# A change to a kernel

A Trainium2 kernel in raw Bass. Each change is traced through the code before it is run; then its result is given, and at the end why.

## The inputs

From the reference program:

~~~python
kernel_name = 'mk_xattn_ffn_d2_seqx_r4_321b9f'
~~~

The reference program's inputs, by name, type and shape:

~~~text
x: float32 [4, 512, 512]
ctx_2048: float32 [4, 64, 512]
mask_BxS2_bk0: bool [4, 64]
L0_ffn_ln1_w: float32 [512]
L0_ffn_ln2_w: float32 [512]
L0_ffn_kv_d_w: float32 [512, 128]
L0_ffn_q_d_w: float32 [512, 128]
L0_ffn_k_u_w: float32 [128, 256]
L0_ffn_v_u_w: float32 [128, 512]
L0_ffn_q_u_w: float32 [128, 256]
L0_ffn_rope_k_w: float32 [512, 256]
L0_ffn_rope_q_w: float32 [128, 256]
L0_ffn_o_w: float32 [512, 512]
L0_ffn_sh_gate: float32 [512, 256]
L0_ffn_sh_up: float32 [512, 256]
L0_ffn_sh_down: float32 [256, 512]
L0_ffn_r_gate: float32 [7, 512, 256]
L0_ffn_r_up: float32 [7, 512, 256]
L0_ffn_r_down: float32 [7, 256, 512]
L0_ffn_router_w: float32 [512, 7]
L0_ffn_router_b: float32 [7]
L1_ffn_router_w: float32 [32, 512]
L1_ffn_w_gate: float32 [32, 512, 192]
L1_ffn_w_up: float32 [32, 512, 192]
L1_ffn_w_down: float32 [32, 192, 512]
~~~

## The kernel

This version passes the check below. Parts that the changes do not touch are left out, as marked.

~~~python
# ... lines 1 to 7 stand in the diff
TOKENS = BATCH * SEQ
TILES = TOKENS // P
TPB = SEQ // P
DC = D // P
KEYS = 64
HEADS, HD = 16, 32
ROT = HD // 2
LAT = 128
EPS = 1e-5
SPARE = P
BLOCKS = TOKENS // P
RING = 4
# ... lines 20 to 25 stand in the diff
                  ("cos", TPB * ROT), ("sin", TPB * ROT // 2), ("expert", 32), ("offset0", 8),
                  ("offset1", 32), ("token", TILES), ("tile", 2)]:
    CONST[_name] = (_at, _at + _n)
    _at += _n
CONST_COLS = _at
class Moe:
# ... lines 32 to 42 left out
        self.cols = DC * self.up + len(self.fc) * D
# ... lines 44 to 55 left out
    def run(self, ins):
        self.did(ins)
        self.wait()
# ... lines 59 to 66 left out
def build(nc, a, out, stop=None, debug=None):
    ctx = ExitStack()
    def sb(name, shape, dt=F32):
        return ctx.enter_context(nc.sbuf_tensor(name, shape, dt))
    def sem(name):
        return ctx.enter_context(nc.semaphore(name))
    with ctx:
# ... lines 74 to 83 left out
        for moe in (MOE0, MOE1):
            n = moe.name
            dram[n] = {
                "rows": nc.dram_tensor(f"{n}_rows", (TOKENS + SPARE, D), F32, kind="Internal").ap(),
                "sum": nc.dram_tensor(f"{n}_sum", (TOKENS + SPARE, D), F32, kind="Internal").ap(),
                "slots": nc.dram_tensor(f"{n}_slots", (moe.blocks * P, 2), F32, kind="Internal").ap(),
# ... lines 90 to 107 left out
def dump(nc, debug, d, before, moe):
    with nc.semaphore("dumped") as s, nc.Block() as block:
        @block.sync
        def _(sp):
            sp.dma_start(debug[0], d["rows"]).then_inc(s, 16)
            sp.dma_start(debug[1], d["sum"]).then_inc(s, 16)
# ... lines 114 to 119 left out
        "prob": sb(f"{moe.name}_prob", [P, TPB, max(n, 8)]), "logit": sb(f"{moe.name}_logit", [P, TPB, n]),
# ... lines 121 to 127 left out
def choose(nc, steps, r, moe, c, token, before, masked):
# ... lines 129 to 153 left out
    ins.then_inc(masked, 1)
# ... lines 155 to 159 left out
        last = nc.tensor.matmul(o, m["ones"][:, :], before[:, t, :], start=False, stop=True)
# ... lines 161 to 178 left out
def front(nc, a, m, c, dram, s_init):
    ctx = ExitStack()
    with ctx:
        def sb(name, shape, dt=F32):
            return ctx.enter_context(nc.sbuf_tensor(name, shape, dt))
        def sem(name):
            return ctx.enter_context(nc.semaphore(name))
        ps, x, ctx_sb = m["psum"], m["x"], m["ctx"]
        GH = P // HD
        w_kvd, w_qd = sb("w_kvd", [P, DC, LAT]), sb("w_qd", [P, DC, LAT])
        w_kr = sb("w_kr", [P, DC, D // 2])
        w_q = sb("w_q", [LAT, D])
        w_ku, w_vu = sb("w_ku", [LAT, D // 2]), sb("w_vu", [LAT, D])
        w_o = sb("w_o", [P, DC, D])
        w_rt = sb("w_rt", [P, DC, MOE0.routed])
        bias_rt = sb("bias_rt", [P, MOE0.routed])
        ln1, ln2 = sb("ln1", [P, D]), sb("ln2", [P, D])
        ctx_heads = sb("ctx_heads", [P, BATCH, DC, GH * KEYS])
# ... lines 197 to 203 stand in the diff
        y, z = sb("y", [P, TPB, D]), sb("z", [P, TPB, D])
        z_t = sb("z_t", [P, DC, SEQ])
        kv_d, q_d = sb("kv_d", [LAT, SEQ]), sb("q_d", [LAT, SEQ])
        v_sb = sb("v_sb", [P, TPB, D])
        qk = sb("qk", [P, 2, 2 * HEADS, HD])
        rot_a, rot_b = sb("rot_a", [P, 2 * HEADS, ROT]), sb("rot_b", [P, 2 * HEADS, ROT])
        q_t, k_t = sb("q_t", [P, DC, SEQ]), sb("k_t", [P, DC, SEQ])
        neg_top = sb("neg_top", [P, 2, 2])
# ... lines 212 to 224 stand in the diff
        block = ctx.enter_context(nc.Block())
        @block.sync
        def _(sp):
            sp.dma_start(m["const"][:, :], a["const"]).then_inc(S["const"], 16)
            for half in range(2):
# ... lines 230 to 249 left out
            with sp.Fori(0, BATCH) as b:
                sp.wait_ge(S["hn"], TPB * (b + 1))
                sp.dma_start(r0["sum"][bass.ds(b * SEQ, SEQ), :].rearrange("(t p) d -> p t d", p=P), acc[:, :, :]).then_inc(S["rows_out"], 16)
                sp.dma_start(r0["rows"][bass.ds(b * SEQ, SEQ), :].rearrange("(t p) d -> p t d", p=P), hn[:, :, :]).then_inc(S["rows_out"], 16)
                hold(sp, S["rows_out"], 32 * (b + 1), m["passed"]["sp"])
        @block.gpsimd
        def _(pool):
# ... lines 257 to 263 left out
            g.memset(r["prob"][:, :, :], -1.0).then_inc(S["ones_set"], 1)
            pool.wait_ge(S["ones_set"], 1)
            pool.wait_ge(s_init, 96)
            with pool.Fori(0, BATCH) as b:
                own = Steps(pool, S["pool"], b * 4)
                pool.wait_ge(S["eps0"], b + 1)
                g.tensor_tensor(rstd[:, 0:1], var_e[:, 0:1], m["power"][:, 0:1], ALU.pow).then_inc(S["rstd0"], 1)
                pool.wait_ge(S["var1"], b + 1)
                own.run(g.tensor_tensor(rstd[:, :], var_e[:, :], m["power"][:, 0:TPB], ALU.pow))
                own.run(g.tensor_tensor(rms[:, :], rstd[:, :], rstd[:, :], ALU.mult))
                own.run(g.tensor_tensor(rms[:, :], rms[:, :], mv[:, :, 1], ALU.mult))
                own.run(g.tensor_tensor(rms[:, :], rms[:, :], m["eps"][:, :], ALU.add))
                g.tensor_tensor(rms[:, :], rms[:, :], m["power"][:, 0:TPB], ALU.pow).then_inc(S["rstd1"], 1)
                assert own.n == 4
                pool.wait_ge(S["var2"], b + 1)
                g.tensor_tensor(rms[:, :], var_e[:, :], m["power"][:, 0:TPB], ALU.pow).then_inc(S["rms2"], 1)
# ... lines 280 to 296 stand in the diff
                for j in range(2):
                    sc.activation(att0_t[:, 4 * j:4 * j + 4, :].rearrange("p c q -> p (c q)"), ps[:, 4 + j, :], ACT.Copy).then_inc(S["p0_ts"], 1)
                for t in range(TPB):
                    act.wait_ge(S["zt"], b * TPB + t + 1)
                    sc.activation(z_t[:, :, t * P:(t + 1) * P], ps[:, t, :].rearrange("p (c q) -> p c q", q=P), ACT.Copy).then_inc(S["zts"], 1)
                act.wait_ge(S["kvd"], b + 1)
                sc.activation(kv_d[:, :], ps[:, 4, :], ACT.Copy).then_inc(S["kvds"], 1)
                for t in range(TPB):
                    i = t % 2
                    act.wait_ge(S["pp"], b * TPB + t + 1)
                    if t >= 2:
                        act.wait_ge(S["qkt"], b * TPB + t - 1)
                    sc.activation(qk[:, i, :, 0:ROT], ps[:, 2 * i, :].rearrange("p (h e) -> p h e", e=ROT), ACT.Copy).then_inc(S["qkp"], 1)
                    act.wait_ge(S["pv_"], b * TPB + t + 1)
# ... lines 311 to 319 stand in the diff
                        act.wait_ge(S["pt"], b * NS + s - 1)
                    for e in range(2):
# ... lines 322 to 335 stand in the diff
                        act.wait_ge(S["logit"], b * TPB + t - 1)
# ... lines 337 to 343 stand in the diff
            dve.wait_ge(S["const"], 48)
            pre = Steps(dve, S["acts"])
# ... lines 346 to 351 stand in the diff
                for b in range(BATCH):
                    last = v.tensor_copy(ctx_pairs[rows, b, :, half * HD:(half + 1) * HD], pairs[rows, b, :, half, :])
            for b in range(BATCH):
                dve.wait_ge(S["ctxt"], b + 1)
                for g in range(GH):
                    rows = slice(g * HD, (g + 1) * HD)
# ... lines 358 to 363 left out
            with dve.Fori(0, BATCH) as b:
                own = Steps(dve, S["dve"], b * DVE_STEPS, m["passed"]["dve"])
                def stats_of(src, t):
                    own.did(v.bn_stats(stats[:, t, :], src))
                    own.hold()
                    own.did(v.bn_aggr(mv[:, t, :], stats[:, t, :]))
                xq = tile_at(x, b * TPB + TPB - 1)
                stats_of(xq, 0)
# ... lines 372 to 378 stand in the diff
                    own.did(v.tensor_tensor(xt, xt, ps[:, 3, :], ALU.add))
                dve.wait_ge(S["s0"], b + 1)
                s2 = ps[:, 1:3, :].rearrange("p a (h k) -> p (a h) k", k=KEYS)
                own.run(v.scalar_tensor_tensor(att0[:, :, :], s2, HD ** -0.5, c["allowed"].unsqueeze(1).to_broadcast([P, HEADS, KEYS]), ALU.mult, ALU.mult))
                own.run(v.tensor_tensor(att0[:, :, :], att0[:, :, :], c["barred"].unsqueeze(1).to_broadcast([P, HEADS, KEYS]), ALU.add))
                own.run(v.tensor_reduce(top0[:, :], att0[:, :, :], AX.X, ALU.max))
                v.tensor_tensor(att0[:, :, :], att0[:, :, :], top0[:, :].unsqueeze(2).to_broadcast([P, HEADS, KEYS]), ALU.subtract).then_inc(S["shift0"], 1)
                dve.wait_ge(S["e0"], b + 1)
                own.run(v.tensor_reduce(sum0[:, :], att0[:, :, :], AX.X, ALU.add))
                own.run(v.reciprocal(sum0[:, :], sum0[:, :]))
                v.tensor_tensor(att0[:, :, :], att0[:, :, :], sum0[:, :].unsqueeze(2).to_broadcast([P, HEADS, KEYS]), ALU.mult).then_inc(S["p0"], 1)
# ... lines 390 to 395 left out
                v.tensor_scalar(var_e[:, :], mv[:, :, 1], EPS, None, ALU.add).then_inc(S["var1"], 1)
                dve.wait_ge(S["rstd1"], b + 1)
                for t in range(TPB):
                    own.run(v.tensor_scalar(y[:, t, :], tile_at(x, b * TPB + t), mv[:, t, 0:1], rstd[:, t:t + 1], ALU.subtract, ALU.mult))
                    v.scalar_tensor_tensor(z[:, t, :], y[:, t, :], rms[:, t:t + 1], ln1[:, :], ALU.mult, ALU.mult).then_inc(S["z"], 1)
                dve.wait_ge(S["qd"], b + 1)
                v.tensor_copy(q_d[:, :], ps[:, 5, :]).then_inc(S["qds"], 1)
                for t in range(TPB):
# ... lines 404 to 406 left out
                    cos = c["cos"][:, t * ROT:(t + 1) * ROT].unsqueeze(1).to_broadcast([P, 2 * HEADS, ROT])
                    sin = c["sin"][:, t * ROT // 2:(t + 1) * ROT // 2].unsqueeze(1).to_broadcast([P, 2 * HEADS, ROT // 2])
                    own.did(v.tensor_tensor(rot_a[:, :, :], src, cos, ALU.mult))
                    own.did(v.tensor_tensor(rot_b[:, :, 0:ROT // 2], src[:, :, ROT // 2:ROT], sin, ALU.mult))
                    own.did(v.tensor_tensor(rot_b[:, :, ROT // 2:ROT], src[:, :, 0:ROT // 2], sin, ALU.mult))
                    own.wait()
                    if t >= 2:
                        dve.wait_ge(S["qkt"], b * TPB + t - 1)
                    own.did(v.tensor_tensor(qk[:, i, :, ROT:ROT + ROT // 2], rot_a[:, :, 0:ROT // 2], rot_b[:, :, 0:ROT // 2], ALU.subtract))
                    v.tensor_tensor(qk[:, i, :, ROT + ROT // 2:HD], rot_a[:, :, ROT // 2:ROT], rot_b[:, :, ROT // 2:ROT], ALU.add).then_inc(S["qkr"], 1)
# ... lines 417 to 450 stand in the diff
                own.run(v.tensor_tensor(var_e[:, :], mv[:, :, 0], mv[:, :, 0], ALU.mult))
                v.scalar_tensor_tensor(var_e[:, :], var_e[:, :], EPS, mv[:, :, 1], ALU.add, ALU.add).then_inc(S["var2"], 1)
                dve.wait_ge(S["rms2"], b + 1)
                for t in range(TPB):
                    v.scalar_tensor_tensor(hn[:, t, :], h[:, t, :], rms[:, t:t + 1], ln2[:, :], ALU.mult, ALU.mult).then_inc(S["hn"], 1)
                dve.wait_ge(S["logit"], b * TPB + TPB)
                n = MOE0.routed
                v.tensor_tensor(r["logit"][:, :, :], ps[:, 6, 0:TPB * 8].rearrange("p (t e) -> p t e", e=8)[:, :, 0:n],
                                bias_rt[:, :].unsqueeze(1).to_broadcast([P, TPB, n]), ALU.add).then_inc(S["lgs"], 1)
                dve.wait_ge(S["lge"], b + 1)
                own.run(v.tensor_scalar(r["logit"][:, :, :], r["logit"][:, :, :], 1.0, None, ALU.add))
                own.run(v.reciprocal(r["prob"][:, :, 0:n], r["logit"][:, :, :]))
                token = c["token"][:, bass.ds(b * TPB, TPB)]
                choose(nc, own, r, MOE0, c, token, m["before0"], S["masked"])
                dve.wait_ge(S["ranked"], b + 1)
                slots(nc, own, r, MOE0, c, m, m["before0"], 7, c["offset0"][:, 0:n]).then_inc(S["slotted"], 1)
                dve.wait_ge(S["scattered"], 16 * TPB * MOE0.top * (b + 1))
                dve.wait_ge(S["rows_out"], 32 * (b + 1))
                assert own.n == DVE_STEPS, own.n
        @block.tensor
        def _(pe):
            mm, tr = nc.tensor.matmul, nc.tensor.transpose
            ident = c["ident"]
            pe.wait_ge(S["const"], 48)
            for b in range(BATCH):
                for k in range(DC):
                    last = tr(ps[:, b, k * KEYS:(k + 1) * KEYS], ctx_sb[0:KEYS, b, k * P:(k + 1) * P], ident[0:KEYS, 0:KEYS])
# ... lines 478 to 480 left out
            pe.wait_ge(S["weights"], 16 * 12)
            with pe.Fori(0, BATCH) as b:
                def four(bank, src):
                    for k in range(DC):
                        last = tr(ps[:, bank, k * P:(k + 1) * P], src[:, k * P:(k + 1) * P], ident)
# ... lines 486 to 492 stand in the diff
                              ctx_heads[:, bass.ds(b, 1), k, :].rearrange("p a n -> p (a n)"), start=True, stop=True)
                last.then_inc(S["s0"], 1)
                pe.wait_ge(S["p0"], b + 1)
                flat = att0[:, :, :].rearrange("p h k -> p (h k)")
                for j in range(HEADS // 2):
                    last = tr(ps[:, 4 + j // 4, (j % 4) * P:(j % 4 + 1) * P], flat[:, j * P:(j + 1) * P], ident)
                last.then_inc(S["p0_t"], 1)
                pe.wait_ge(S["p0_ts"], 2 * (b + 1))
                for j in range(HEADS // 2):
                    last = mm(ps[:, 6, j * 2 * HD:(j + 1) * 2 * HD], att0_t[:, j, :],
                              ctx_pairs[:, bass.ds(b, 1), j, :].rearrange("p a n -> p (a n)"), start=True, stop=True)
                last.then_inc(S["o0"], 1)
                for t in range(TPB):
                    pe.wait_ge(S["z"], b * TPB + t + 1)
                    four(t, z[:, t, :]).then_inc(S["zt"], 1)
# ... lines 508 to 514 left out
                def project(t):
# ... lines 516 to 519 left out
                    mm(ps[:, 2 * i, 256:512], kv_d[:, q], w_ku[:, :], start=True, stop=True).then_inc(S["pp"], 1)
# ... lines 521 to 524 left out
                    mm(ps[:, 6 + i, :], kv_d[:, q], w_vu[:, :], start=True, stop=True).then_inc(S["pv_"], 1)
                project(0)
                for t in range(TPB):
# ... lines 528 to 531 left out
                    if t >= 1:
                        pe.wait_ge(S["qts"], b * TPB + t)
                        pe.wait_ge(S["kts"], b * TPB + t)
                    flat = qk[:, t % 2, :, :].rearrange("p h e -> p (h e)")
                    four(4, flat[:, 0:D])
                    four(5, flat[:, D:2 * D]).then_inc(S["qkt"], 1)
# ... lines 538 to 546 stand in the diff
                    for e in range(2):
# ... lines 548 to 590 stand in the diff
                    if t >= 2:
                        pe.wait_ge(S["hnts"], b * TPB + t - 1)
                    four(4 + t % 2, hn[:, t, :]).then_inc(S["hnt"], 1)
                    pe.wait_ge(S["hnts"], b * TPB + t + 1)
                    for k in range(DC):
                        last = mm(ps[:, 6, t * 8:t * 8 + MOE0.routed], hn_t[:, t % 2, k, :], w_rt[:, k, :], start=(k == 0), stop=(k == DC - 1))
                    last.then_inc(S["logit"], 1)
                pe.wait_ge(S["masked"], b + 1)
                places(nc, r, MOE0, c, m, m["before0"], 7).then_inc(S["ranked"], 1)
                pe.wait_ge(S["scattered"], 16 * TPB * MOE0.top * (b + 1))
def mixture(nc, a, m, c, d, moe, before, out):
    ctx = ExitStack()
    with ctx:
        def sb(name, shape, dt=F32):
            return ctx.enter_context(nc.sbuf_tensor(f"{moe.name}_{name}", shape, dt))
        def sem(name):
            return ctx.enter_context(nc.semaphore(f"{moe.name}_{name}"))
        ps = m["psum"]
        E, N, G, I = moe.experts, moe.tiles, moe.groups, moe.inner
        full, n_fc = E * BLOCKS, len(moe.fc)
        ident = c["ident"]
# ... lines 612 to 619 left out
        pair_i, pair = sb("pair_i", [P, G], I32), sb("pair", [P, G, 2])
# ... lines 621 to 632 left out
        S = {n: sem(n) for n in ("counted chain tiled blocks flipped tables listed ready copied rt rts up silu "
                                 "hidden ht hts down res added stored").split()}
# ... lines 635 to 642 left out
        def _(sp):
# ... lines 644 to 670 left out
            if out is not None:
                sp.wait_ge(S["added"], 16 * N)
                sp.dma_start(out.rearrange("b s d -> (b s) d"), d["sum"][0:TOKENS, :]).then_inc(S["stored"], 16)
                sp.wait_ge(S["stored"], 16)
        @block_.gpsimd
        def _(pool):
# ... lines 677 to 689 left out
            def tiles(g, last):
                for u in range(GROUP):
# ... lines 692 to 697 left out
                    pool.indirect_dma_start(d["sum"], bass.IndirectOffsetOnAxis(idx[u][:, :], 0), res[u % RESULTS][:, :], None,
                                            compute_op=ALU.add).then_inc(S["added"], 16)
# ... lines 700 to 704 left out
        def _(act):
            sc = nc.scalar
            def flip(t, u):
# ... lines 708 to 710 left out
                sc.activation(rows_t[i][:, :, :].rearrange("p c q -> p (c q)"), ps[:, i, :], ACT.Copy).then_inc(S["rts"], 1)
            def silu(t, u):
# ... lines 713 to 715 left out
                sc.activation(gate[i][:, :], ps[:, 2 + i, 0:I], ACT.Silu).then_inc(S["silu"], 1)
            def tiles(g, last):
                for u in range(GROUP):
# ... lines 719 to 725 left out
                    sc.activation(res[u % RESULTS][:, :], ps[:, 5 + i, :], ACT.Copy, scale=weight[:, bass.ds(t, 1)]).then_inc(S["res"], 1)
# ... lines 727 to 732 left out
        def _(dve):
# ... lines 734 to 754 left out
            v.tensor_scalar(block[:, :], block_f[:, :], float(full), None, ALU.add).then_inc(S["blocks"], 1)
# ... lines 756 to 758 left out
            v.tensor_copy(pair[:, :, 1], begun[:, :]).then_inc(S["tiled"], 1)
# ... lines 760 to 775 left out
            def tiles(g, last):
                for u in range(GROUP):
# ... lines 778 to 780 left out
                    v.tensor_tensor(hid[i][:, :], gate[i][:, :], ps[:, 2 + i, I:2 * I], ALU.mult).then_inc(S["hidden"], 1)
# ... lines 782 to 784 left out
        def _(pe):
            mm, tr = nc.tensor.matmul, nc.tensor.transpose
            mm(ps[:, 0, 0:moe.routed], m["ones"][:, :], before[:, TPB, :], start=True, stop=True).then_inc(S["counted"], 1)
# ... lines 788 to 815 left out
            def tiles(g, last):
                at = load(0, g * GROUP, 0, RING - 1)
                for u in range(GROUP):
# ... lines 819 to 837 left out
                    at = at_next
# ... lines 839 to 842 left out
def middle(nc, a, m, c, dram):
    ctx = ExitStack()
    with ctx:
        def sb(name, shape, dt=F32):
            return ctx.enter_context(nc.sbuf_tensor("m_" + name, shape, dt))
        def sem(name):
            return ctx.enter_context(nc.semaphore("m_" + name))
        ps, x, ctx_sb = m["psum"], m["x"], m["ctx"]
# ... lines 851 to 854 left out
        stats, mv, rstd, var_e = sb("stats", [P, TPB, 6]), sb("mv", [P, TPB, 2]), sb("rstd", [P, TPB]), sb("var_e", [P, TPB])
        xn, xn_t = sb("xn", [P, TPB, D]), sb("xn_t", [P, DC, SEQ])
        att, top, den = sb("att", [P, TPB, KEYS]), sb("top", [P, TPB]), sb("den", [P, TPB])
        att_t = sb("att_t", [KEYS, TPB, P])
        x3, hn, hn_t = sb("x3", [P, TPB, D]), sb("hn", [P, TPB, D]), sb("hn_t", [P, 2, DC, P])
# ... lines 860 to 863 left out
        S = {n: sem(n) for n in names}
# ... lines 865 to 867 left out
        def _(sp):
            sp.dma_start(mask_u8[:, :, :].rearrange("p b k -> p (b k)"), a["mask_BxS2_bk0"].rearrange("b k -> (b k)").partition_broadcast(P)).then_inc(S["mask"], 16)
            for b in range(BATCH):
                sp.dma_start(x[:, b * TPB:(b + 1) * TPB, :], r0["sum"][b * SEQ:(b + 1) * SEQ, :].rearrange("(t p) d -> p t d", p=P)).then_inc(S["x_in"], 16)
            sp.dma_start(w_rt[:, :, :], a["L1_router_t"].rearrange("(c p) n -> p c n", p=P)).then_inc(S["w"], 16)
            with sp.Fori(0, BATCH) as b:
                sp.wait_ge(S["x3"], TPB * (b + 1))
                sp.dma_start(r1["sum"][bass.ds(b * SEQ, SEQ), :].rearrange("(t p) d -> p t d", p=P), x3[:, :, :]).then_inc(S["rows_out"], 16)
                sp.wait_ge(S["hn"], TPB * (b + 1))
                sp.dma_start(r1["rows"][bass.ds(b * SEQ, SEQ), :].rearrange("(t p) d -> p t d", p=P), hn[:, :, :]).then_inc(S["rows_out"], 16)
                hold(sp, S["rows_out"], 32 * (b + 1), m["passed"]["sp"])
        @block.gpsimd
        def _(pool):
            g = nc.gpsimd
            with pool.Fori(0, BATCH) as b:
                pool.wait_ge(S["var"], b + 1)
                g.tensor_tensor(rstd[:, :], var_e[:, :], m["power"][:, 0:TPB], ALU.pow).then_inc(S["rstd"], 1)
                pool.wait_ge(S["var2"], b + 1)
                g.tensor_tensor(rstd[:, :], var_e[:, :], m["power"][:, 0:TPB], ALU.pow).then_inc(S["rstd2"], 1)
                hold(pool, S["slotted"], b + 1, m["passed"]["pool"])
                scatter(pool, r, MOE1, r1["slots"], S["scattered"])
                pool.wait_ge(S["scattered"], 16 * TPB * MOE1.top * (b + 1))
        @block.scalar
        def _(act):
            sc = nc.scalar
            with act.Fori(0, BATCH) as b:
                for t in range(TPB):
                    act.wait_ge(S["xt"], b * TPB + t + 1)
                    sc.activation(xn_t[:, :, t * P:(t + 1) * P], ps[:, t, :].rearrange("p (c q) -> p c q", q=P), ACT.Copy).then_inc(S["xts"], 1)
                act.wait_ge(S["shift"], b + 1)
                sc.activation(att[:, :, :], att[:, :, :], ACT.Exp).then_inc(S["e"], 1)
                act.wait_ge(S["pt"], b + 1)
                sc.activation(att_t[:, :, :].rearrange("p t q -> p (t q)"), ps[0:KEYS, 5, :], ACT.Copy).then_inc(S["pts"], 1)
                for t in range(TPB):
                    act.wait_ge(S["hnt"], b * TPB + t + 1)
                    if t >= 2:
                        act.wait_ge(S["logit"], b * TPB + t - 1)
                    sc.activation(hn_t[:, t % 2, :, :].rearrange("p c q -> p (c q)"), ps[:, t % 2, :], ACT.Copy).then_inc(S["hnts"], 1)
                act.wait_ge(S["lsh"], b + 1)
                sc.activation(r["logit"][:, :, :], r["logit"][:, :, :], ACT.Exp).then_inc(S["le"], 1)
        DVE_STEPS = 51
        @block.vector
        def _(dve):
            v = nc.vector
            pre = Steps(dve, S["masked"])
# ... lines 913 to 918 left out
            with dve.Fori(0, BATCH) as b:
# ... lines 920 to 927 left out
                v.tensor_scalar(var_e[:, :], mv[:, :, 1], EPS, None, ALU.add).then_inc(S["var"], 1)
                dve.wait_ge(S["rstd"], b + 1)
                for t in range(TPB):
                    v.tensor_scalar(xn[:, t, :], tile_at(x, b * TPB + t), mv[:, t, 0:1], rstd[:, t:t + 1], ALU.subtract, ALU.mult).then_inc(S["xn"], 1)
# ... lines 932 to 936 left out
                v.tensor_tensor(att[:, :, :], att[:, :, :], top[:, :].unsqueeze(2).to_broadcast([P, TPB, KEYS]), ALU.subtract).then_inc(S["shift"], 1)
# ... lines 938 to 941 left out
                v.tensor_tensor(att[:, :, :], att[:, :, :], den[:, :].unsqueeze(2).to_broadcast([P, TPB, KEYS]), ALU.mult).then_inc(S["p"], 1)
                for t in range(TPB):
                    dve.wait_ge(S["o"], b * TPB + t + 1)
                    v.tensor_tensor(x3[:, t, :], tile_at(x, b * TPB + t), ps[:, 6 + t % 2, :], ALU.add).then_inc(S["x3"], 1)
# ... lines 946 to 948 left out
                v.tensor_scalar(var_e[:, :], mv[:, :, 1], EPS, None, ALU.add).then_inc(S["var2"], 1)
                dve.wait_ge(S["rstd2"], b + 1)
                for t in range(TPB):
                    v.tensor_scalar(hn[:, t, :], x3[:, t, :], mv[:, t, 0:1], rstd[:, t:t + 1], ALU.subtract, ALU.mult).then_inc(S["hn"], 1)
                dve.wait_ge(S["logit"], TPB * (b + 1))
                lg = ps[:, 2, 0:TPB * N].rearrange("p (t e) -> p t e", e=N)
                own.run(v.tensor_reduce(top_l[:, :], lg, AX.X, ALU.max))
                v.tensor_tensor(r["logit"][:, :, :], lg, top_l[:, :].unsqueeze(2).to_broadcast([P, TPB, N]), ALU.subtract).then_inc(S["lsh"], 1)
                dve.wait_ge(S["le"], b + 1)
                own.run(v.tensor_reduce(sum_l[:, :], r["logit"][:, :, :], AX.X, ALU.add))
                own.run(v.reciprocal(sum_l[:, :], sum_l[:, :]))
                own.run(v.tensor_tensor(r["prob"][:, :, :], r["logit"][:, :, :], sum_l[:, :].unsqueeze(2).to_broadcast([P, TPB, N]), ALU.mult))
                token = c["token"][:, bass.ds(b * TPB, TPB)]
                choose(nc, own, r, MOE1, c, token, m["before1"], S["masked"])
                dve.wait_ge(S["ranked"], b + 1)
                slots(nc, own, r, MOE1, c, m, m["before1"], 3, c["offset1"]).then_inc(S["slotted"], 1)
                dve.wait_ge(S["scattered"], 16 * TPB * MOE1.top * (b + 1))
                dve.wait_ge(S["rows_out"], 32 * (b + 1))
                assert own.n == DVE_STEPS, own.n
        @block.tensor
        def _(pe):
            mm, tr = nc.tensor.matmul, nc.tensor.transpose
            ident = c["ident"]
            pe.wait_ge(S["w"], 16)
            with pe.Fori(0, BATCH) as b:
                def four(bank, src):
                    for k in range(DC):
                        last = tr(ps[:, bank, k * P:(k + 1) * P], src[:, k * P:(k + 1) * P], ident)
                    return last
                for t in range(TPB):
                    pe.wait_ge(S["xn"], b * TPB + t + 1)
                    four(t, xn[:, t, :]).then_inc(S["xt"], 1)
# ... lines 981 to 989 left out
                last.then_inc(S["pt"], 1)
                hold(pe, S["pts"], b + 1, m["passed"]["pe"])
                for t in range(TPB):
                    if t >= 2:
                        hold(pe, S["x3"], b * TPB + t - 1, m["passed"]["pe"])
                    mm(ps[:, 6 + t % 2, :], att_t[:, t, :], tile_at(ctx_sb, b)[0:KEYS, :], start=True, stop=True).then_inc(S["o"], 1)
                for t in range(TPB):
                    pe.wait_ge(S["hn"], b * TPB + t + 1)
                    if t >= 2:
                        pe.wait_ge(S["hnts"], b * TPB + t - 1)
                    four(t % 2, hn[:, t, :]).then_inc(S["hnt"], 1)
                    pe.wait_ge(S["hnts"], b * TPB + t + 1)
                    for k in range(DC):
                        last = mm(ps[:, 2, t * N:(t + 1) * N], hn_t[:, t % 2, k, :], w_rt[:, k, :], start=(k == 0), stop=(k == DC - 1))
                    last.then_inc(S["logit"], 1)
                pe.wait_ge(S["masked"], 3 + b + 1)
                places(nc, r, MOE1, c, m, m["before1"], 3).then_inc(S["ranked"], 1)
                pe.wait_ge(S["scattered"], 16 * TPB * MOE1.top * (b + 1))
# ... lines 1008 to 1051 left out
~~~

## The check

Each version is built for the chip and then run in the instruction-level simulator with its race detector on. The run must end, and the outputs must be finite and agree with the reference within bounds. A version can fail by a data race, a semaphore race, a deadlock, NaN or inf, wrong values, a read of memory that it has not written, or a refusal by the build. The simulator fills memory that was never written with NaN and refuses most reads of bytes that still belong to an earlier tile.

## Change 1, to the kernel above

~~~diff
--- before.py
+++ after.py
@@ -1,7 +1,7 @@
 from contextlib import ExitStack
 import concourse.bass as bass
 from concourse import mybir
-F32, I32, U32, U8 = mybir.dt.float32, mybir.dt.int32, mybir.dt.uint32, mybir.dt.uint8
+F32, BF16, I32, U32, U8 = mybir.dt.float32, mybir.dt.bfloat16, mybir.dt.int32, mybir.dt.uint32, mybir.dt.uint8
 ALU, ACT, AX = mybir.AluOpType, mybir.ActivationFunctionType, mybir.AxisListType
 P = 128
 BATCH, SEQ, D = 4, 512, 512
@@ -20,6 +20,13 @@
 GROUP = 8
 RESULTS = 4
 AHEAD = 4
+QUERY_ORDER = (3, 0, 2, 1)
+STEPS = [(i, hp) for pair in (QUERY_ORDER[0:2], QUERY_ORDER[2:4]) for hp in range(HEADS // 2) for i in pair]
+NS = len(STEPS)
+def tiles_through(s):
+    return sum(hp == HEADS // 2 - 1 for _, hp in STEPS[:max(0, s - 1)])
+def wide_steps(s):
+    return sum(i >= 2 for i, _ in STEPS[:s])
 CONST = {}
 _at = 0
 for _name, _n in [("ident", P), ("earlier", P), ("future", P), ("allowed", KEYS), ("barred", KEYS),
@@ -197,7 +204,6 @@
         ctx_pairs = sb("ctx_pairs", [P, BATCH, HEADS // 2, 2 * HD])
         stats, mv, rstd = sb("stats", [P, TPB, 6]), sb("mv", [P, TPB, 2]), sb("rstd", [P, TPB])
         rms, var_e = sb("rms", [P, TPB]), sb("var_e", [P, TPB])
-        xn, xn_t = sb("xn", [P, D]), sb("xn_t", [P, DC, P])
         att0 = sb("att0", [P, HEADS, KEYS])
         top0, sum0 = sb("top0", [P, HEADS]), sb("sum0", [P, HEADS])
         att0_t = sb("att0_t", [P, HEADS // 2, P])
@@ -212,13 +218,15 @@
         prob = sb("prob", [P, 2, 2, SEQ])
         prob_t = sb("prob_t", [P, 2, 2 * TPB, P])
         den = sb("den", [P, TPB, HEADS])
-        att, att_t = sb("att", [P, TPB, D]), sb("att_t", [P, 2, DC, P])
+        over_den, att_t = sb("over_den", [P, HEADS, HD]), sb("att_t", [P, TPB, DC, P])
+        ident16, future16 = sb("ident16", [P, P], BF16), sb("future16", [P, P], BF16)
         h, acc, hn = v_sb, y, z
+        xn, xn_t = z[:, 0, :], att_t[:, 0]
         hn_t = sb("hn_t", [P, 2, DC, P])
         r = route_memory(sb, MOE0)
         names = ("const x weights ones_set eps0 rstd0 xn0 xn0_t xn0_ts s0 mean0 shift0 e0 p0 p0_t p0_ts o0 var1 "
                  "rstd1 z zt zts kvd qd kvds qds pp pr pv_ qkp qkr vs qkt qts kts st ntop pexp pt pta ptb pv "
-                 "attd hres at ats oproj var2 rms2 hn hnt hnts logit lgs lge masked ranked slotted scattered rows_out "
+                 "rden rdt rdts attd hres oproj var2 rms2 hn hnt hnts logit lgs lge masked ranked slotted scattered rows_out "
                  "dve pool ctxt ctxts acts blocks_set").split()
         S = {n: sem("f_" + n) for n in names}
         r0 = dram["moe0"]
@@ -280,17 +288,18 @@
                 hold(pool, S["slotted"], b + 1, m["passed"]["pool"])
                 scatter(pool, r, MOE0, r0["slots"], S["scattered"])
                 pool.wait_ge(S["scattered"], 16 * TPB * MOE0.top * (b + 1))
-        def prob_t_second(act, sc, b, s, ns):
-            act.wait_ge(S["pt"], b * ns + s + 1)
-            act.wait_ge(S["pv"], b * ns + s - 1)
-            w = (s // (HEADS // 2) + 1) * 2 * P - 512
+        def prob_t_second(act, sc, b, s):
+            act.wait_ge(S["pt"], b * NS + s + 1)
+            if s >= 2:
+                act.wait_ge(S["pv"], b * NS + s - 1)
+            w = (STEPS[s][0] + 1) * 2 * P - 512
             sc.activation(prob_t[:, s % 2, 4:4 + w // P, :].rearrange("p c q -> p (c q)"), ps[:, 5, 0:w], ACT.Copy).then_inc(S["ptb"], 1)
         @block.scalar
         def _(act):
             sc = nc.scalar
             with act.Fori(0, BATCH) as b:
                 act.wait_ge(S["xn0_t"], b + 1)
-                sc.activation(xn_t[:, :, :].rearrange("p c q -> p (c q)"), ps[:, 0, :], ACT.Copy).then_inc(S["xn0_ts"], 1)
+                sc.activation(xn_t.rearrange("p c q -> p (c q)"), ps[:, 0, :], ACT.Copy).then_inc(S["xn0_ts"], 1)
                 act.wait_ge(S["shift0"], b + 1)
                 sc.activation(att0[:, :, :], att0[:, :, :], ACT.Exp).then_inc(S["e0"], 1)
                 act.wait_ge(S["p0_t"], b + 1)
@@ -311,9 +320,7 @@
                     sc.activation(v_sb[:, t, :], ps[:, 6 + i, :], ACT.Copy).then_inc(S["vs"], 1)
                     act.wait_ge(S["qkt"], b * TPB + t + 1)
                     sc.activation(q_t[:, :, t * P:(t + 1) * P], ps[:, 4, :].rearrange("p (c q) -> p c q", q=P), ACT.Copy).then_inc(S["qts"], 1)
-                NS = TPB * HEADS // 2
-                for s in range(NS):
-                    i, hp = s // (HEADS // 2), s % (HEADS // 2)
+                for s, (i, hp) in enumerate(STEPS):
                     n, u = (i + 1) * P, s % 2
                     act.wait_ge(S["ntop"], b * NS + s + 1)
                     if s >= 2:
@@ -322,14 +329,10 @@
                         ins = sc.activation(prob[:, u, e, 0:n], ps[:, 2 * u + e, 0:n], ACT.Exp, bias=neg_top[:, u, e:e + 1],
                                             scale=HD ** -0.5, accum_out=den[:, i, 2 * hp + e:2 * hp + e + 1])
                     ins.then_inc(S["pexp"], 1)
-                    if s >= 1 and (s - 1) // (HEADS // 2) >= 2:
-                        prob_t_second(act, sc, b, s - 1, NS)
-                prob_t_second(act, sc, b, NS - 1, NS)
-                for t in range(TPB):
-                    act.wait_ge(S["at"], b * TPB + t + 1)
-                    if t >= 2:
-                        act.wait_ge(S["oproj"], b * TPB + t - 1)
-                    sc.activation(att_t[:, t % 2, :, :].rearrange("p c q -> p (c q)"), ps[:, t % 2, :], ACT.Copy).then_inc(S["ats"], 1)
+                    if s >= 1 and STEPS[s - 1][0] >= 2:
+                        prob_t_second(act, sc, b, s - 1)
+                if STEPS[NS - 1][0] >= 2:
+                    prob_t_second(act, sc, b, NS - 1)
                 for t in range(TPB):
                     act.wait_ge(S["hnt"], b * TPB + t + 1)
                     if t >= 2:
@@ -337,7 +340,7 @@
                     sc.activation(hn_t[:, t % 2, :, :].rearrange("p c q -> p (c q)"), ps[:, 4 + t % 2, :], ACT.Copy).then_inc(S["hnts"], 1)
                 act.wait_ge(S["lgs"], b + 1)
                 sc.activation(r["logit"][:, :, :], r["logit"][:, :, :], ACT.Exp, scale=-1.0).then_inc(S["lge"], 1)
-        DVE_STEPS = 115
+        DVE_STEPS = 111
         @block.vector
         def _(dve):
             v = nc.vector
@@ -346,6 +349,8 @@
             pre.did(v.memset(ctx_heads[:, :, :, :], 0.0))
             pre.did(v.memset(ctx_pairs[:, :, :, :], 0.0))
             pre.wait()
+            v.tensor_copy(ident16[:, :], c["ident"])
+            v.tensor_copy(future16[:, :], c["future"])
             pairs = ctx_sb[:, :, :].rearrange("p b (j two e) -> p b j two e", two=2, e=HD)
             for half in range(2):
                 rows = slice(half * KEYS, (half + 1) * KEYS)
@@ -372,7 +377,7 @@
                 own.wait()
                 v.tensor_scalar(var_e[:, 0:1], mv[:, 0, 1:2], EPS, None, ALU.add).then_inc(S["eps0"], 1)
                 dve.wait_ge(S["rstd0"], b + 1)
-                v.tensor_scalar(xn[:, :], xq, mv[:, 0, 0:1], rstd[:, 0:1], ALU.subtract, ALU.mult).then_inc(S["xn0"], 1)
+                v.tensor_scalar(xn, xq, mv[:, 0, 0:1], rstd[:, 0:1], ALU.subtract, ALU.mult).then_inc(S["xn0"], 1)
                 dve.wait_ge(S["mean0"], b + 1)
                 for t in range(TPB - 1):
                     xt = tile_at(x, b * TPB + t)
@@ -417,34 +422,42 @@
                     dve.wait_ge(S["qkt"], b * TPB + t + 1)
                     dve.wait_ge(S["qkr"], b * TPB + t + 1)
                     v.tensor_copy(k_t[:, :, t * P:(t + 1) * P], ps[:, 5, :].rearrange("p (c q) -> p c q", q=P)).then_inc(S["kts"], 1)
-                NS = TPB * HEADS // 2
-                for s in range(NS + 1):
+                def denominators(i, s):
+                    dve.wait_ge(S["pexp"], b * NS + s + 1)
+                    if QUERY_ORDER[0] != i:
+                        dve.wait_ge(S["rdt"], b * TPB + QUERY_ORDER.index(i))
+                    v.reciprocal(over_den[:, :, :], den[:, i, :].unsqueeze(2).to_broadcast([P, HEADS, HD])).then_inc(S["rden"], 1)
+                def attended(i, s):
+                    dve.wait_ge(S["rdt"], b * TPB + QUERY_ORDER.index(i) + 1)
+                    v.tensor_copy(att_t[:, i].rearrange("p c q -> p (c q)"), ps[:, 5, :]).then_inc(S["rdts"], 1)
+                    dve.wait_ge(S["pv"], b * NS + s + 1)
+                    dve.wait_ge(S["rdts"], b * TPB + QUERY_ORDER.index(i) + 1)
+                    v.tensor_tensor(att_t[:, i].rearrange("p c q -> p (c q)"), ps[:, 6 + i % 2, :],
+                                    att_t[:, i].rearrange("p c q -> p (c q)"), ALU.mult).then_inc(S["attd"], 1)
+                for s in range(NS + 2):
                     if s < NS:
-                        i, u = s // (HEADS // 2), s % 2
+                        i, u = STEPS[s][0], s % 2
                         n = (i + 1) * P
                         dve.wait_ge(S["st"], b * NS + s + 1)
                         if s >= 2:
                             dve.wait_ge(S["pexp"], b * NS + s - 1)
                         own.run(v.tensor_reduce(neg_top[:, u, :], ps[:, 2 * u:2 * u + 2, 0:n], AX.X, ALU.max))
                         v.tensor_scalar(neg_top[:, u, :], neg_top[:, u, :], -(HD ** -0.5), None, ALU.mult).then_inc(S["ntop"], 1)
-                    if s >= 1:
+                    if 1 <= s <= NS:
                         q = s - 1
-                        w = min(512, (q // (HEADS // 2) + 1) * 2 * P)
+                        w = min(512, (STEPS[q][0] + 1) * 2 * P)
                         dve.wait_ge(S["pt"], b * NS + q + 1)
                         if q >= 2:
                             dve.wait_ge(S["pv"], b * NS + q - 1)
                         v.tensor_copy(prob_t[:, q % 2, 0:w // P, :].rearrange("p c q -> p (c q)"), ps[:, 4, 0:w]).then_inc(S["pta"], 1)
-                        if (q + 1) % (HEADS // 2) == 0:
-                            i = q // (HEADS // 2)
-                            dve.wait_ge(S["pexp"], b * NS + q + 1)
-                            own.run(v.reciprocal(den[:, i, :], den[:, i, :]))
-                            dve.wait_ge(S["pv"], b * NS + q + 1)
-                            v.tensor_tensor(att[:, i, :].rearrange("p (h e) -> p h e", e=HD), ps[:, 6 + i % 2, :].rearrange("p (h e) -> p h e", e=HD),
-                                            den[:, i, :].unsqueeze(2).to_broadcast([P, HEADS, HD]), ALU.mult).then_inc(S["attd"], 1)
-                for t in range(TPB):
-                    dve.wait_ge(S["oproj"], b * TPB + t + 1)
-                    v.tensor_tensor(h[:, t, :], y[:, t, :], ps[:, 2 + t % 2, :], ALU.add).then_inc(S["hres"], 1)
-                    dve.wait_ge(S["hres"], b * TPB + t + 1)
+                    if s >= 2 and STEPS[s - 2][1] == HEADS // 2 - 1:
+                        attended(STEPS[s - 2][0], s - 2)
+                    if 1 <= s <= NS and STEPS[s - 1][1] == HEADS // 2 - 1:
+                        denominators(STEPS[s - 1][0], s - 1)
+                for n, t in enumerate(QUERY_ORDER):
+                    dve.wait_ge(S["oproj"], b * TPB + n + 1)
+                    v.tensor_tensor(h[:, t, :], y[:, t, :], ps[:, n, :], ALU.add).then_inc(S["hres"], 1)
+                    dve.wait_ge(S["hres"], b * TPB + n + 1)
                     own.did(v.tensor_tensor(acc[:, t, :], tile_at(x, b * TPB + t), h[:, t, :], ALU.add))
                     stats_of(h[:, t, :], t)
                 own.wait()
@@ -486,7 +499,7 @@
                     return last
                 mm(ps[:, 3, :], m["mean_w"][:, :], tile_at(ctx_sb, b)[0:KEYS, :], start=True, stop=True).then_inc(S["mean0"], 1)
                 pe.wait_ge(S["xn0"], b + 1)
-                four(0, xn[:, :]).then_inc(S["xn0_t"], 1)
+                four(0, xn).then_inc(S["xn0_t"], 1)
                 pe.wait_ge(S["xn0_ts"], b + 1)
                 for k in range(DC):
                     last = mm(ps[:, 1 + k // 2, (k % 2) * 256:(k % 2) * 256 + 256], xn_t[:, k, :],
@@ -538,9 +551,8 @@
                 pe.wait_ge(S["qts"], TPB * (b + 1))
                 pe.wait_ge(S["kts"], TPB * (b + 1))
                 pe.wait_ge(S["vs"], TPB * (b + 1))
-                NS = TPB * HEADS // 2
                 def scores(s):
-                    i, hp, u = s // (HEADS // 2), s % (HEADS // 2), s % 2
+                    (i, hp), u = STEPS[s], s % 2
                     n = (i + 1) * P
                     if s >= 2:
                         pe.wait_ge(S["pexp"], b * NS + s - 1)
@@ -548,43 +560,50 @@
                         k, g = (2 * hp + e) // GH, (2 * hp + e) % GH
                         rows = slice(g * HD, (g + 1) * HD)
                         mm(ps[:, 2 * u + e, 0:n], q_t[rows, k, i * P:(i + 1) * P], k_t[rows, k, 0:n], start=True, stop=False)
-                        last = mm(ps[:, 2 * u + e, n - P:n], ident, c["future"], start=False, stop=True)
+                        last = mm(ps[:, 2 * u + e, n - P:n], ident16[:, :], future16[:, :], start=False, stop=True)
                     last.then_inc(S["st"], 1)
+                def attend(s):
+                    (i, hp), u = STEPS[s], s % 2
+                    pe.wait_ge(S["pta"], b * NS + s + 1)
+                    if i >= 2:
+                        pe.wait_ge(S["ptb"], b * wide_steps(NS) + wide_steps(s + 1))
+                    if hp == 0 and QUERY_ORDER.index(i) >= 2:
+                        pe.wait_ge(S["attd"], b * TPB + (2 if i % 2 == QUERY_ORDER[1] % 2 else 1))
+                    for j in range(i + 1):
+                        for e in range(2):
+                            k, g = (2 * hp + e) // GH, (2 * hp + e) % GH
+                            cols = slice((2 * hp + e) * HD, (2 * hp + e + 1) * HD)
+                            last = mm(ps[g * HD:(g + 1) * HD, 6 + i % 2, k * P:(k + 1) * P], v_sb[:, j, cols],
+                                      prob_t[:, u, 2 * j + e, :], start=(j == 0), stop=(j == i))
+                    last.then_inc(S["pv"], 1)
+                def denominators(i, s):
+                    n = QUERY_ORDER.index(i)
+                    pe.wait_ge(S["rden"], b * TPB + n + 1)
+                    pe.wait_ge(S["ptb"], b * wide_steps(NS) + wide_steps(s))
+                    if n >= 1:
+                        pe.wait_ge(S["rdts"], b * TPB + n)
+                    four(5, over_den[:, :, :].rearrange("p h e -> p (h e)")).then_inc(S["rdt"], 1)
                 scores(0)
-                for s in range(NS):
-                    i, hp, u = s // (HEADS // 2), s % (HEADS // 2), s % 2
+                for s in range(NS + 2):
                     if s + 1 < NS:
                         scores(s + 1)
-                    pe.wait_ge(S["pexp"], b * NS + s + 1)
-                    if s >= 1:
-                        pe.wait_ge(S["pta"], b * NS + s)
-                        if (s - 1) // (HEADS // 2) >= 2:
-                            pe.wait_ge(S["ptb"], b * (NS // 2) + s - NS // 2)
-                    for j in range(i + 1):
-                        for e in range(2):
-                            q = 2 * j + e
-                            last = tr(ps[:, 4 + q // 4, (q % 4) * P:(q % 4 + 1) * P], prob[:, u, e, j * P:(j + 1) * P], ident)
-                    last.then_inc(S["pt"], 1)
-                    pe.wait_ge(S["pta"], b * NS + s + 1)
-                    if i >= 2:
-                        pe.wait_ge(S["ptb"], b * (NS // 2) + s + 1 - NS // 2)
-                        if hp == 0:
-                            pe.wait_ge(S["attd"], b * TPB + i - 1)
-                    for e in range(2):
-                        cols = slice((2 * hp + e) * HD, (2 * hp + e + 1) * HD)
-                        for j in range(i + 1):
-                            last = mm(ps[:, 6 + i % 2, cols], prob_t[:, u, 2 * j + e, :], v_sb[:, j, cols], start=(j == 0), stop=(j == i))
-                    last.then_inc(S["pv"], 1)
-                for t in range(TPB):
-                    pe.wait_ge(S["attd"], b * TPB + t + 1)
-                    if t >= 2:
-                        pe.wait_ge(S["oproj"], b * TPB + t - 1)
-                    four(t % 2, att[:, t, :]).then_inc(S["at"], 1)
-                    pe.wait_ge(S["ats"], b * TPB + t + 1)
-                    if t >= 2:
-                        pe.wait_ge(S["hres"], b * TPB + t - 1)
+                    if s >= 2 and STEPS[s - 2][1] == HEADS // 2 - 1:
+                        denominators(STEPS[s - 2][0], s)
+                    if 1 <= s <= NS:
+                        attend(s - 1)
+                    if s < NS:
+                        pe.wait_ge(S["pexp"], b * NS + s + 1)
+                        if STEPS[s][0] >= 2 and tiles_through(s) > 0:
+                            pe.wait_ge(S["rdts"], b * TPB + tiles_through(s))
+                        for j in range(STEPS[s][0] + 1):
+                            for e in range(2):
+                                q = 2 * j + e
+                                last = tr(ps[:, 4 + q // 4, (q % 4) * P:(q % 4 + 1) * P], prob[:, s % 2, e, j * P:(j + 1) * P], ident)
+                        last.then_inc(S["pt"], 1)
+                for n, t in enumerate(QUERY_ORDER):
+                    pe.wait_ge(S["attd"], b * TPB + n + 1)
                     for k in range(DC):
-                        last = mm(ps[:, 2 + t % 2, :], att_t[:, t % 2, k, :], w_o[:, k, :], start=(k == 0), stop=(k == DC - 1))
+                        last = mm(ps[:, n, :], att_t[:, t, k, :], w_o[:, k, :], start=(k == 0), stop=(k == DC - 1))
                     last.then_inc(S["oproj"], 1)
                 for t in range(TPB):
                     pe.wait_ge(S["hn"], b * TPB + t + 1)
~~~

### Trace

1. The hunks, in order.
   - Header: the `BF16` name.
   - Module level: `QUERY_ORDER = (3, 0, 2, 1)`, `STEPS`, `NS`, `tiles_through`, `wide_steps`.
   - Memory: `xn`, `xn_t` and `att` lose their own space. `xn` becomes `z[:, 0, :]` and `xn_t` becomes `att_t[:, 0]`. `att_t` grows to TPB tiles. `over_den`, `ident16`, `future16` are new.
   - Semaphores: `at`, `ats` go; `rden`, `rdt`, `rdts` come.
   - ScalarE: `prob_t_second` indexes by `STEPS`; the `att_t` copies go.
   - VectorE: DVE_STEPS 115 to 111, bf16 copies, `denominators`, `attended`, residual in query order from `ps[:, n, :]`.
   - TensorE: bf16 mask matmul, `attend` with transposed output into banks 6/7, `denominators` into bank 5, a pipelined loop to NS + 2, and `oproj` into banks 0-3.

2. Schedule numbers. HEADS // 2 = 8, so NS = 32. Steps 0..15 alternate i = 3, 0; steps 16..31 alternate i = 2, 1. The hp = 7 steps are 14 (i=3), 15 (i=0), 30 (i=2), 31 (i=1). Even steps are wide, so `wide_steps(32)` = 16. `tiles_through(16)` counts `STEPS[:15]`, giving 1; `tiles_through(18)` gives 2.

3. Space. Removed: 2 KiB + 2 KiB + 8 KiB. Added: 4 KiB for `att_t`, 2 KiB for `over_den`, 0.5 KiB for bf16. The total falls.

4. Step count. Four `own.run(v.reciprocal(den...))` calls are gone and no `own` call is added: 115 - 4 = 111, matching the assert.

5. Alias `xn` = `z[:, 0, :]`, also `hn`. Can the new `xn` overwrite `hn` still in use? The previous trip's VectorE ends after `logit` and `rows_out` >= 32(b+1), so PE and the DMA have read `hn`. Within a trip, `z[:, 0]` is written after the `s0` wait, and `s0` follows PE's read of `xn`. This alias holds.

6. Alias `xn_t` = `att_t[:, 0]`. ScalarE writes it after `xn0_t`, which depends on `xn0`, which VectorE issues after the last trip's `oproj` waits. PE reads it before `s0`. `attended(0)` writes it much later, after `s0`. Both directions are ordered.

7. `ident16` and `future16` carry no increment. Their source is covered by `dve.wait_ge(S["const"], 48)`. Could `scores(0)` read them early? It follows `kts` waits, whose increments come from much later VectorE instructions on a strict FIFO queue, with several semaphore round trips between. Both matmul operands are bf16 and the output is fp32 PSUM. The constant's value is not in the printed lines; a large finite negative mask survives rounding unless it is near the fp32 limit.

8. First trips. PE s=0: `scores(1)`, wait `pexp` >= 1, eight transposes into banks 4 and 5, `pt` = 1. VectorE s=1 needs `st` 2 (available), then copies w = 512 for q=0. ScalarE s=1 does exp 1, then `prob_t_second(0)` with `pt` >= 1 and w = 512. PE s=1: `scores(2)` waits `pexp` 1; `attend(0)` waits `pta` 1 and `ptb` 1; then the transposes of step 1 use only bank 4.

9. The removed waits ahead of the transposes were `pta` >= s and `ptb`. `attend(s-1)` now runs first and waits `pta` >= s, and `ptb` if step s-1 is wide. If it is narrow, the previous wide step's `ptb` was awaited in `attend(s-2)`. Banks 4 and 5 are thus drained before rewriting.

10. `prob` and `prob_t`. exp s waits `pt` >= s-1, so step s-2 has been transposed. The copy for q waits `pv` >= q-1, so step q-2 has been consumed. In `prob_t_second` the wait is skipped only for s < 2; in later batches the preceding `oproj` and `hn` chain already orders the old reads.

11. Seam, s=16. PE: `scores(17)` waits `pexp` 16. `denominators(3, 16)` waits `rden` 1, issued in VectorE s=15, and `ptb` 8, issued after exp 15. It fills bank 5 and sets `rdt` 1. `attend(15)` waits `pta` 16: VectorE s=16 copies q=15 before it blocks on `rdt`. `attended(3, 14)` then waits `rdt` 1, `rdts` 1 and `pv` 15. The transposes of step 16 touch bank 5 and wait `rdts` 1. No cycle here.

12. s=17. `denominators(0, 17)` needs `rden` 2, `ptb` 9, `rdts` 1. `ptb` 9 follows exp 17, which needs `ntop` 18, which VectorE s=17 issues before `attended(0, 15)`. `prob_t_second(16)` needs `pt` 17 and `pv` 15, both issued. Then `attend(16)`, i=2 in bank 6, waits `attd` 2; VectorE's second `attended` needs `pv` 16, from `attend(15)` in s=16. `attend(17)`, i=1 in bank 7, waits `attd` 1, the i=3 tile of bank 7. Each bank waits for its own reader. Step 18's transposes wait `rdts` 2.

13. Tail. s=32: `denominators(2, 32)` needs `rden` 3, `ptb` 16, `rdts` 2; `attend(31)` needs `pta` 32. s=33: `denominators(1, 33)` needs `rden` 4, `rdts` 3, and `wide_steps(33)` is still 16. VectorE s=33 needs `rdt` 4 and `pv` 32. Totals per batch are rden, rdt, rdts, attd 4 each, ptb 16, matching every base. `over_den` is rewritten only after `rdt` reaches the tile's index.

14. Written bits in `attend`. With j outer and e inner, two groups are open together in one bank. Does `start=True` for e=1 clear e=0's bits? Heads 2hp and 2hp+1 have g = 0/1 or 2/3, hence different 32-partition quadrants. The Trainium skill's page "PSUM — Partial Sum Buffer" says groups in different quadrants of one bank are independent. They also use one full row range, so no row-tile collision arises.

15. Values. Output [32 channels, 128 queries] goes to partition g*32, columns k*128: channel k*128 + g*32 + e, which is head*32 + e. The transposed `over_den` puts 1/den of that same head there. The product is the required stationary operand for `w_o[:, k, :]`. All 16 heads fill the bank. The multiply has one PSUM input, and its SBUF input is awaited through `rdts`.

16. Operand rules. Output starts are 0/32/64/96, listed as column positions in the page "TensorE: Matmul & The Clock Gate". The reciprocal takes a broadcast SBUF input. The partial index `att_t[:, i]` depends on the builder.

17. `oproj`. Banks 0-3 were last read by exps 30 and 31, and PE waited `pexp` 32 in s=31. Each n has its own bank, so the removed `hres` wait is unnecessary. VectorE reads `ps[:, n, :]` after `oproj` n+1, and `h` = `v_sb` is free because `attend(31)` precedes `oproj` on PE. Next trip's `mean0` into bank 3 follows PE's `hn` waits, which follow all residual reads.

18. Weighing. No fault appears in the printed lines. The riskiest new access is the reuse of bank 5 for reciprocals between wide steps; `pe.wait_ge(S["rdts"], b * TPB + tiles_through(s))` and the `ptb` wait close it. Remaining doubt lies in the unseen mask constant and builder handling of column-tiled fp32 output. The forecast is that the version will pass.

Verdict before the run: it passes the check (chance of passing: 85 in 100).

### Result

The version passed the check.

## Why change 1 passed

A near version failed with a data race:

~~~text
RaceCondition: Single-core race (core 0)
READ(att) without proper synchronization with prior op WRITE(att) which is DVE instruction #193, but this READ is only synchronized with DVE instructions through #189.
Prior Instruction I-1138 : DVE TensorTensor wait:S[f_pv]>=R[DVE_tmp_1110] out=[dt.float32@att_set+512:[[2048, 128], [1, 512]]] in=[dt.float32@psum_set+3584:[[4096, 128], [1, 512]], dt.float32@den_set+16:[[64, 128], [1, 16], [0, 32]]] op=AluOpType.mult  update:S[f_attd]++1
[cut]
~~~

From that version to this one (the hunks that bear on the fault; 6 others are left out):

~~~diff
--- before.py
+++ after.py
@@ -426,10 +423,16 @@
                     dve.wait_ge(S["qkr"], b * TPB + t + 1)
                     v.tensor_copy(k_t[:, :, t * P:(t + 1) * P], ps[:, 5, :].rearrange("p (c q) -> p c q", q=P)).then_inc(S["kts"], 1)
+                def denominators(i, s):
+                    dve.wait_ge(S["pexp"], b * NS + s + 1)
+                    if QUERY_ORDER[0] != i:
+                        dve.wait_ge(S["rdt"], b * TPB + QUERY_ORDER.index(i))
+                    v.reciprocal(over_den[:, :, :], den[:, i, :].unsqueeze(2).to_broadcast([P, HEADS, HD])).then_inc(S["rden"], 1)
                 def attended(i, s):
-                    dve.wait_ge(S["pexp"], b * NS + s + 1)
-                    own.run(v.reciprocal(den[:, i, :], den[:, i, :]))
+                    dve.wait_ge(S["rdt"], b * TPB + QUERY_ORDER.index(i) + 1)
+                    v.tensor_copy(att_t[:, i].rearrange("p c q -> p (c q)"), ps[:, 5, :]).then_inc(S["rdts"], 1)
                     dve.wait_ge(S["pv"], b * NS + s + 1)
-                    v.tensor_tensor(att[:, i, :].rearrange("p (h e) -> p h e", e=HD), ps[:, 6 + i % 2, :].rearrange("p (h e) -> p h e", e=HD),
-                                    den[:, i, :].unsqueeze(2).to_broadcast([P, HEADS, HD]), ALU.mult).then_inc(S["attd"], 1)
+                    dve.wait_ge(S["rdts"], b * TPB + QUERY_ORDER.index(i) + 1)
+                    v.tensor_tensor(att_t[:, i].rearrange("p c q -> p (c q)"), ps[:, 6 + i % 2, :],
+                                    att_t[:, i].rearrange("p c q -> p (c q)"), ALU.mult).then_inc(S["attd"], 1)
                 for s in range(NS + 2):
                     if s < NS:
@@ -565,33 +570,39 @@
                     if hp == 0 and QUERY_ORDER.index(i) >= 2:
                         pe.wait_ge(S["attd"], b * TPB + (2 if i % 2 == QUERY_ORDER[1] % 2 else 1))
-                    for e in range(2):
-                        cols = slice((2 * hp + e) * HD, (2 * hp + e + 1) * HD)
-                        for j in range(i + 1):
-                            last = mm(ps[:, 6 + i % 2, cols], prob_t[:, u, 2 * j + e, :], v_sb[:, j, cols], start=(j == 0), stop=(j == i))
+                    for j in range(i + 1):
+                        for e in range(2):
+                            k, g = (2 * hp + e) // GH, (2 * hp + e) % GH
+                            cols = slice((2 * hp + e) * HD, (2 * hp + e + 1) * HD)
+                            last = mm(ps[g * HD:(g + 1) * HD, 6 + i % 2, k * P:(k + 1) * P], v_sb[:, j, cols],
+                                      prob_t[:, u, 2 * j + e, :], start=(j == 0), stop=(j == i))
                     last.then_inc(S["pv"], 1)
+                def denominators(i, s):
+                    n = QUERY_ORDER.index(i)
+                    pe.wait_ge(S["rden"], b * TPB + n + 1)
+                    pe.wait_ge(S["ptb"], b * wide_steps(NS) + wide_steps(s))
+                    if n >= 1:
+                        pe.wait_ge(S["rdts"], b * TPB + n)
+                    four(5, over_den[:, :, :].rearrange("p h e -> p (h e)")).then_inc(S["rdt"], 1)
                 scores(0)
-                for s, (i, hp) in enumerate(STEPS):
-                    u = s % 2
+                for s in range(NS + 2):
                     if s + 1 < NS:
                         scores(s + 1)
-                    if s >= 1:
+                    if s >= 2 and STEPS[s - 2][1] == HEADS // 2 - 1:
+                        denominators(STEPS[s - 2][0], s)
+                    if 1 <= s <= NS:
                         attend(s - 1)
-                    pe.wait_ge(S["pexp"], b * NS + s + 1)
-                    for j in range(i + 1):
-                        for e in range(2):
-                            q = 2 * j + e
-                            last = tr(ps[:, 4 + q // 4, (q % 4) * P:(q % 4 + 1) * P], prob[:, u, e, j * P:(j + 1) * P], ident)
-                    last.then_inc(S["pt"], 1)
-                attend(NS - 1)
-                for t in range(TPB):
-                    pe.wait_ge(S["attd"], b * TPB + t + 1)
-                    if t >= 2:
-                        pe.wait_ge(S["oproj"], b * TPB + t - 1)
-                    four(t % 2, att[:, t, :]).then_inc(S["at"], 1)
-                    pe.wait_ge(S["ats"], b * TPB + t + 1)
-                    if t >= 2:
-                        pe.wait_ge(S["hres"], b * TPB + t - 1)
+                    if s < NS:
+                        pe.wait_ge(S["pexp"], b * NS + s + 1)
+                        if STEPS[s][0] >= 2 and tiles_through(s) > 0:
+                            pe.wait_ge(S["rdts"], b * TPB + tiles_through(s))
+                        for j in range(STEPS[s][0] + 1):
+                            for e in range(2):
+                                q = 2 * j + e
+                                last = tr(ps[:, 4 + q // 4, (q % 4) * P:(q % 4 + 1) * P], prob[:, s % 2, e, j * P:(j + 1) * P], ident)
+                        last.then_inc(S["pt"], 1)
+                for n, t in enumerate(QUERY_ORDER):
+                    pe.wait_ge(S["attd"], b * TPB + n + 1)
                     for k in range(DC):
-                        last = mm(ps[:, 2 + t % 2, :], att_t[:, t % 2, k, :], w_o[:, k, :], start=(k == 0), stop=(k == DC - 1))
+                        last = mm(ps[:, n, :], att_t[:, t, k, :], w_o[:, k, :], start=(k == 0), stop=(k == DC - 1))
                     last.then_inc(S["oproj"], 1)
                 for t in range(TPB):
~~~

The easiest place to break is the pairing of a completion count with a tile once tiles finish in the order `QUERY_ORDER = (3, 0, 2, 1)`. `attd` counts finishes, not tile numbers: 1 means tile 3, 2 tile 0, 3 tile 2, 4 tile 1.

In the near version the output loop ran `for t in range(TPB)` with `pe.wait_ge(S["attd"], b * TPB + t + 1)` and then read `att[:, t, :]`. The message names the write at `att_set+512`, from `psum_set+3584` (bank 7) and `den_set+16`: tile 1, the fourth finish. The only printed read of those bytes is that of t = 1, which waits only for count 2. The t = 0 read also waits one count too few, but the earlier `pta` wait of `attend(NS - 1)` covers tile 0's write.

The passing version walks `for n, t in enumerate(QUERY_ORDER)`, waits `attd` n + 1 and reads `att_t[:, t, k, :]`, so count and tile agree. VectorE's residual loop pairs `oproj` n + 1, bank n and tile t in the same way.

The deciding rule, that a read must be ordered after the write of its own bytes, comes from the message; the finish order comes from the code. Bank 5's reuse is separately held by the `ptb` and `rdts` waits.

On a chip. No chip run of this version is shown, and a pass in the simulator leaves that open.

The trace in hindsight. The forecast was right. Steps 11 to 13 closed the reuse of bank 5 and the slot cycles, and their counts hold: `tiles_through(16)` is 1, `tiles_through(18)` is 2, `ptb` reaches 8, 9 and 16. The risk that broke the near version was not tested: step 17 covers banks and `hres` but never pairs `attd` n + 1 with tile t, and step 18 names bank 5 as the riskiest access. The simulator pass settles, for the simulator and build, the doubts on the mask in bf16, the column-tiled output and the `att_t[:, i]` indexing. Step 7 rested on an unprinted constant and step 16 on a guess about the builder.

To carry over. When a change makes tiles finish in another order, write out which tile each count of the completion semaphore stands for, and check every consumer's wait against the tile it then reads.
